# A change to a kernel

A Trainium2 kernel in Tile for eight cores. Each change is traced through the code before it is run; then its result is given, and at the end why.

## The inputs

From the reference program:

~~~python
kernel_name = 'mk_audio_tower_d2_tok_audfeat1024_r4_413e8f'
~~~

The reference program's inputs, by name, type and shape, before any split over the cores:

~~~text
x: bfloat16 [8, 128, 256]
L0_tok_W: bfloat16 [256, 128]
L0_tok_b: bfloat16 [256]
L0_attn_Wq: bfloat16 [256, 256]
L0_attn_Wk: bfloat16 [256, 256]
L0_attn_Wv: bfloat16 [256, 256]
L0_attn_Wo: bfloat16 [256, 256]
L0_attn_bo: bfloat16 [256]
L0_ffn_gate_w: bfloat16 [8, 256]
L0_ffn_gate_b: bfloat16 [8]
L0_ffn_w1: bfloat16 [8, 256, 1024]
L0_ffn_b1: bfloat16 [8, 1024]
L0_ffn_w2: bfloat16 [8, 1024, 256]
L0_ffn_b2: bfloat16 [8, 256]
L1_attn_ln_gamma: bfloat16 [256]
L1_attn_ln_beta: bfloat16 [256]
L1_attn_Wq: bfloat16 [256, 256]
L1_attn_bq: bfloat16 [256]
L1_attn_Wk: bfloat16 [256, 256]
L1_attn_bk: bfloat16 [256]
L1_attn_Wv: bfloat16 [256, 256]
L1_attn_bv: bfloat16 [256]
L1_attn_Wo: bfloat16 [256, 256]
L1_attn_bo: bfloat16 [256]
L1_attn_mu: bfloat16 [1, 1, 1, 1]
L1_ffn_weight: bfloat16 [256, 256]
L1_ffn_bias: bfloat16 [256]
~~~

## The kernel

This version passes the check below.

~~~python
import contextlib
import math
import concourse.bass as bass
import concourse.tile as tile
from concourse import mybir
F32 = mybir.dt.float32
BF = mybir.dt.bfloat16
I32 = mybir.dt.int32
ACT = mybir.ActivationFunctionType
ALU = mybir.AluOpType
AX = mybir.AxisListType
D = 256
T = 256
H = 16
E = 8
HID = 1024
LIMIT = 60.0
LN_EXP_SET = "natural_log_exp_and_others"
def input_shard_spec():
    return {"x": (("core_a", "core_b", "hbm"), None, None)}
def kernel(tc, ins, outs):
    nc = tc.nc
    groups = [list(range(8))]
    out = outs[0]
    with contextlib.ExitStack() as es:
        cp = es.enter_context(tc.sbuf_pool(name="const", bufs=1))
        wk = es.enter_context(tc.sbuf_pool(name="work", bufs=2))
        pa = es.enter_context(tc.psum_pool(name="pa", bufs=4))
        pb = es.enter_context(tc.psum_pool(name="pb", bufs=2))
        def PA(shape, dt=F32, name="pA"):
            return pa.tile(shape, dt, tag="A", name=name)
        def PB(shape, dt=F32, name="pB"):
            return pb.tile(shape, dt, tag="B", name=name)
        x_sb = cp.tile([128, T], BF, name="x_sb")
        nc.sync.dma_start(out=x_sb[:], in_=ins["x"][0, :, :])
        tokw = cp.tile([128, 2, 128], BF, name="tokw")
        nc.scalar.dma_start(out=tokw[:], in_=ins["L0_tok_W"][:, :].rearrange("(c p) k -> p c k", p=128))
        raw = {}
        def load_w(nm, eng):
            t = cp.tile([128, 2, D], BF, name="raw_" + nm)
            eng.dma_start(out=t[:], in_=ins[nm][:, :].rearrange("(c p) k -> p c k", p=128))
            raw[nm] = t
        load_w("L0_attn_Wq", nc.sync)
        tokb = cp.tile([1, D], BF, name="tokb")
        nc.scalar.dma_start(out=tokb[:], in_=ins["L0_tok_b"][:].unsqueeze(0))
        for nm in ("L0_attn_Wk", "L0_attn_Wv", "L0_attn_Wo"):
            load_w(nm, nc.sync)
        def load_row(nm):
            t = cp.tile([1, D], BF, name="row_" + nm)
            nc.sync.dma_start(out=t[:], in_=ins[nm][:].unsqueeze(0))
            return t
        bo0 = load_row("L0_attn_bo")
        for nm in ("L1_attn_Wq", "L1_attn_Wk", "L1_attn_Wv", "L1_attn_Wo"):
            load_w(nm, nc.sync)
        gw = cp.tile([8, D], BF, name="gw")
        nc.sync.dma_start(out=gw[:], in_=ins["L0_ffn_gate_w"][:, :])
        gb = cp.tile([128, E], BF, name="gb")
        nc.sync.dma_start(out=gb[:], in_=ins["L0_ffn_gate_b"][:].unsqueeze(0).to_broadcast([128, E]))
        vrows = cp.tile([10, 128], BF, name="vrows")
        for i, nm in enumerate(("L1_attn_ln_gamma", "L1_attn_ln_beta", "L1_attn_bq", "L1_attn_bk", "L1_attn_bv")):
            nc.sync.dma_start(out=vrows[2 * i:2 * i + 2, :], in_=ins[nm][:].rearrange("(c p) -> c p", p=128))
        bo1 = load_row("L1_attn_bo")
        b2 = cp.tile([8, D], BF, name="b2")
        nc.sync.dma_start(out=b2[:], in_=ins["L0_ffn_b2"][:, :])
        b1r = cp.tile([64, 128], BF, name="b1r")
        nc.sync.dma_start(out=b1r[:], in_=ins["L0_ffn_b1"][:, :].rearrange("e (c p) -> (e c) p", p=128))
        w1 = []
        w2 = []
        for e in range(E):
            t = cp.tile([128, 2, HID], BF, name=f"w1_{e}")
            nc.sync.dma_start(out=t[:], in_=ins["L0_ffn_w1"][e, :, :].rearrange("(c p) h -> p c h", p=128))
            w1.append(t)
            t = cp.tile([128, 8, D], BF, name=f"w2_{e}")
            nc.sync.dma_start(out=t[:], in_=ins["L0_ffn_w2"][e, :, :].rearrange("(c p) o -> p c o", p=128))
            w2.append(t)
        load_w("L1_ffn_weight", nc.sync)
        nmu = cp.tile([128, 1], BF, name="nmu")
        nc.sync.dma_start(out=nmu[:], in_=ins["L1_attn_mu"][0, 0, 0, :].unsqueeze(0).to_broadcast([128, 1]))
        ffb = cp.tile([128, D], BF, name="ffb")
        nc.sync.dma_start(out=ffb[:], in_=ins["L1_ffn_bias"][:].unsqueeze(0).to_broadcast([128, D]))
        nc.scalar.preload_act_table_set(LN_EXP_SET)
        idb = cp.tile([128, 128], BF, name="idb")
        nc.gpsimd.memset(idb[:].bitcast(F32), 0.0)
        nc.gpsimd.affine_select(out=idb[:], in_=idb[:], compare_op=ALU.not_equal, fill=1.0, base=0,
                                pattern=[[-1, 128]], channel_multiplier=1)
        idf = cp.tile([128, 128], F32, name="idf")
        nc.gpsimd.tensor_copy(idf[:], idb[:])
        dec = cp.tile([128, T], F32, name="dec")
        nc.vector.memset(dec[:], 0.9)
        eps1 = cp.tile([128, 1], F32, name="eps1")
        nc.vector.memset(eps1[:], 1e-5)
        eps2 = cp.tile([128, 1], F32, name="eps2")
        nc.vector.memset(eps2[:], 1e-11)
        ln05 = cp.tile([128, 1], F32, name="ln05")
        nc.vector.memset(ln05[:], math.log(0.05))
        ones1 = cp.tile([1, 128], BF, name="ones1")
        nc.vector.memset(ones1[:], 1.0)
        twenty = cp.tile([1, 128], BF, name="twenty")
        nc.vector.memset(twenty[:], 20.0)
        def zeros(shape, name, eng):
            t = cp.tile(shape, BF, name=name)
            n = 1
            for s in shape[1:]:
                n *= s
            eng.memset(t[:].bitcast(F32), 0.0)
            return t
        cmask = cp.tile([128, 128], BF, name="cmask")
        nc.gpsimd.memset(cmask[:], 1.0)
        nc.gpsimd.affine_select(out=cmask[:], in_=cmask[:], compare_op=ALU.is_ge, fill=0.0, base=0,
                                pattern=[[1, 128]], channel_multiplier=-1)
        par = cp.tile([128, 2], F32, name="par")
        nc.gpsimd.memset(par[:], 0.0)
        for j in range(4):
            nc.gpsimd.memset(par[32 * j:32 * j + 16, 0:1], 1.0)
        nc.gpsimd.tensor_scalar(par[:, 1:2], par[:, 0:1], -1.0, 1.0, ALU.mult, ALU.add)
        vext = [cp.tile([128, 2, H, 17], BF, name=f"vext{i}") for i in range(2)]
        for i in range(2):
            nc.gpsimd.memset(vext[i][:, :, :, 16:17], 1.0)
        hsel = cp.tile([128, 8], F32, name="hsel")
        nc.gpsimd.memset(hsel[:], 1.0)
        nc.gpsimd.affine_select(out=hsel[:], in_=hsel[:], compare_op=ALU.is_ge, fill=0.0, base=0,
                                pattern=[[-16, 8]], channel_multiplier=1)
        nc.gpsimd.affine_select(out=hsel[:], in_=hsel[:], compare_op=ALU.is_ge, fill=0.0, base=15,
                                pattern=[[16, 8]], channel_multiplier=-1)
        mneg0 = zeros([128, 4, 128], "mneg0", nc.gpsimd)
        nc.gpsimd.affine_select(out=mneg0[:], in_=mneg0[:], compare_op=ALU.is_ge, fill=-1e30, base=0,
                                pattern=[[0, 4], [-1, 128]], channel_multiplier=1)
        mneg1 = zeros([128, 2, 256], "mneg1", nc.gpsimd)
        nc.gpsimd.affine_select(out=mneg1[:], in_=mneg1[:], compare_op=ALU.is_ge, fill=-1e30, base=128,
                                pattern=[[0, 2], [-1, 256]], channel_multiplier=1)
        mrow = cp.tile([128, 1], F32, name="mrow")
        nc.gpsimd.tensor_copy(mrow[:], idf[:, 16:17])
        for j in range(1, 4):
            nc.gpsimd.tensor_tensor(mrow[:], mrow[:], idf[:, 32 * j + 16:32 * j + 17], ALU.add)
        msel = zeros([128, 2, H, 32], "msel", nc.gpsimd)
        ones1f = cp.tile([1, 128], F32, name="ones1f")
        nc.gpsimd.memset(ones1f[:], 1.0)
        x10 = wk.tile([128, 2], F32, name="x10")
        nc.vector.tensor_scalar(x10[:, 0:1], x_sb[:, 0:1], 10.0, None, ALU.mult)
        nc.vector.tensor_scalar(x10[:, 1:2], x_sb[:, T - 1:T], 10.0, None, ALU.mult)
        zf = wk.tile([128, T], F32, name="zf")
        zb = wk.tile([128, T], F32, name="zb")
        nc.vector.tensor_tensor_scan(zf[:], dec[:], x_sb[:], x10[:, 0:1], ALU.mult, ALU.add)
        nc.vector.tensor_tensor_scan(zb[:, ::-1], dec[:], x_sb[:, ::-1], x10[:, 1:2], ALU.mult, ALU.add)
        z = wk.tile([128, T], BF, name="z")
        nc.vector.tensor_tensor(z[:], zf[:], zb[:], ALU.add)
        tokwT = cp.tile([128, D], BF, name="tokwT")
        ps = PA([128, 2, 128], BF)
        for c in range(2):
            nc.tensor.transpose(ps[:, c, :], tokw[:, c, :], idb[:])
        nc.scalar.copy(tokwT[:], ps[:].rearrange("p c k -> p (c k)"))
        h0 = cp.tile([128, 2, D], F32, name="h0")
        ph = [PA([128, D], name=f"ph{t}") for t in range(2)]
        for t in range(2):
            nc.tensor.matmul(ph[t][:], lhsT=twenty[:], rhs=tokb[:], start=True, stop=False)
            nc.tensor.matmul(ph[t][:], lhsT=z[:, t * 128:(t + 1) * 128], rhs=tokwT[:], start=False, stop=True)
        def wT(nm, dst, eng, pad=False, scale=None):
            r = raw[nm]
            ps = PA([128, 2, D], BF, name="psw")
            for k in range(2):
                for c in range(2):
                    nc.tensor.transpose(ps[:, k, c * 128:(c + 1) * 128], r[:, c, k * 128:(k + 1) * 128], idb[:])
            if pad:
                d, s = dst[:, :, :, 0:16], ps[:].rearrange("p k (h d) -> p k h d", d=16)
            else:
                d, s = dst[:], ps[:]
            if eng is nc.vector:
                nc.vector.tensor_scalar(d, s, 1.0 if scale is None else scale, None, ALU.mult)
            elif scale is None:
                nc.scalar.copy(d, s)
            else:
                nc.scalar.mul(d, s, scale)
            return dst
        def layernorm(hs, e_scale, e_bias, dt=BF, lnb=0.0):
            st = wk.tile([128, 2, 6], F32, name="st")
            mv = wk.tile([128, 2, 2], F32, name="mv")
            for t in range(2):
                nc.vector.bn_stats(out=st[:, t, :], in_=hs[t])
            for t in range(2):
                nc.vector.bn_aggr(out=mv[:, t, :], in_=st[:, t, :])
            rs = wk.tile([128, 2], F32, name="rs")
            rl = wk.tile([128, 2], F32, name="rl")
            nc.scalar.activation(rl[:], mv[:, :, 1], ACT.Ln, bias=e_bias, scale=e_scale)
            nc.scalar.activation(rs[:], rl[:], ACT.Exp, scale=-0.5, bias=lnb)
            nb = wk.tile([128, 1], F32, name="nb")
            nc.vector.scalar_tensor_tensor(nb[:], mv[:, 1, 0:1], -1.0, rs[:, 1:2], ALU.mult, ALU.mult)
            xn = [wk.tile([128, D], dt, name=f"xn{t}") for t in range(2)]
            nc.vector.tensor_scalar(xn[0][:], hs[0], mv[:, 0, 0:1], rs[:, 0:1], ALU.subtract, ALU.mult)
            nc.scalar.activation(xn[1][:], hs[1], ACT.Identity, bias=nb[:], scale=rs[:, 1:2])
            return xn
        def transpose_x(xn, dt=BF):
            idn = idb if dt == BF else idf
            xT = wk.tile([128, 2, T], dt, name="xT" if dt == BF else "xTf")
            for t in range(2):
                ps = PA([128, 2, 128], dt, name="psx")
                for c in range(2):
                    nc.tensor.transpose(ps[:, c, :], xn[t][:, c * 128:(c + 1) * 128], idn[:])
                if t == 0:
                    nc.vector.tensor_copy(xT[:, :, 0:128], ps[:])
                else:
                    nc.scalar.copy(xT[:, :, 128:256], ps[:])
            return xT
        def values(li, xT, wv, eng):
            pv = PA([128, 2, D], name="pv")
            vp = vext[li]
            for t in range(2):
                for k in range(2):
                    nc.tensor.matmul(pv[:, t, :], lhsT=xT[:, k, t * 128:(t + 1) * 128], rhs=wv[:, k, :],
                                     start=(k == 0), stop=(k == 1))
            d = vp[:, :, :, 0:16]
            s = pv[:].rearrange("p t (h d) -> p t h d", d=16)
            if eng is nc.vector:
                nc.vector.tensor_copy(d, s)
            else:
                nc.scalar.copy(d, s)
            return vp
        class Attend:
            def __init__(self, vp):
                self.vp = vp
                self.num = [PA([128, H, 17], name=f"num{t}") for t in range(2)]
                self.first = [True, True]
            def add(self, hh, kc, t, p):
                nc.tensor.matmul(self.num[t][:, hh, :], lhsT=p, rhs=self.vp[:, kc, hh, :],
                                 start=self.first[t], stop=True, skip_group_check=True)
                self.first[t] = False
        def attn_output(li, h, att, wo, bo):
            po = [PA([128, D], name=f"po{t}") for t in range(2)]
            for t in range(2):
                nc.tensor.matmul(po[t][:], lhsT=idf[:], rhs=h[:, t, :], start=True, stop=False)
                nc.tensor.matmul(po[t][:], lhsT=ones1[:], rhs=bo[:], start=False, stop=False)
            hn = cp.tile([128, 2, D], F32, name=f"h_attn{li}")
            rr = [wk.tile([128, H, 1], F32, name=f"rr{t}") for t in range(2)]
            aN = [wk.tile([128, H, 16], BF, name=f"aN{t}") for t in range(2)]
            aT = wk.tile([128, 2, T], BF, name="aT")
            for t in range(2):
                nc.vector.reciprocal(rr[t][:], att.num[t][:, :, 16:17])
                nc.vector.tensor_tensor(aN[t][:], att.num[t][:, :, 0:16], rr[t][:].to_broadcast([128, H, 16]), ALU.mult)
                pt = PB([128, 2, 128], BF, name="paT")
                for c in range(2):
                    nc.tensor.transpose(pt[:, c, :], aN[t][:].rearrange("p h d -> p (h d)")[:, c * 128:(c + 1) * 128], idb[:])
                nc.scalar.copy(aT[:, :, t * 128:(t + 1) * 128], pt[:])
                for c in range(2):
                    nc.tensor.matmul(po[t][:], lhsT=aT[:, c, t * 128:(t + 1) * 128], rhs=wo[:, c, :],
                                     start=False, stop=(c == 1))
            return po, hn
        def save(po, hn):
            for t in range(2):
                nc.scalar.copy(hn[:, t, :], po[t][:])
        def qk(xT, wq, wk_, bq, bk):
            qT1 = wk.tile([128, 2, T], BF, name="qT1")
            kTp = [wk.tile([128, 2, T], BF, name=f"kTp{i}") for i in range(2)]
            pk = PB([128, 2, 512], name="pk")
            pq = [PA([128, T], name=f"pq{c}") for c in range(2)]
            for c in range(2):
                for ps, w in ((pk[:, c, 0:T], wk_), (pq[c][:], wq)):
                    for k in range(2):
                        nc.tensor.matmul(ps, lhsT=w[:, k, c * 128:(c + 1) * 128], rhs=xT[:, k, :],
                                         start=(k == 0), stop=(k == 1))
                if bq is None:
                    nc.scalar.copy(qT1[:, c, :], pq[c][:])
                    for pr in range(2):
                        nc.vector.tensor_scalar(kTp[pr][:, c, :], pk[:, c, 0:T], par[:, pr:pr + 1], None, ALU.mult)
                else:
                    nc.scalar.activation(qT1[:, c, :], pq[c][:], ACT.Identity, bias=bq[:, c:c + 1])
                    for pr in range(2):
                        nc.vector.tensor_scalar(kTp[pr][:, c, :], pk[:, c, 0:T], bk[:, c:c + 1], par[:, pr:pr + 1],
                                                ALU.add, ALU.mult)
            return qT1, kTp
        wq0 = cp.tile([128, 2, D], BF, name="wq0")
        wk0 = cp.tile([128, 2, D], BF, name="wk0")
        wv0 = cp.tile([128, 2, D], BF, name="wv0")
        wo0 = cp.tile([128, 2, D], BF, name="wo0")
        wT("L0_attn_Wk", wk0, nc.scalar)
        wT("L0_attn_Wq", wq0, nc.scalar, scale=0.25)
        wT("L0_attn_Wv", wv0, nc.scalar)
        xT = transpose_x(layernorm([ph[0][:], ph[1][:]], 0.05 * 0.05, eps1[:], lnb=ln05[:]))
        for t in range(2):
            nc.scalar.mul(h0[:, t, :], ph[t][:], 0.05)
        qT1, kTp = qk(xT, wq0, wk0, None, None)
        vp = values(0, xT, wv0, nc.scalar)
        wT("L0_attn_Wo", wo0, nc.scalar)
        gwT = cp.tile([128, 2, E], BF, name="gwT")
        ps = PA([128, 2, E], BF)
        for c in range(2):
            nc.tensor.transpose(ps[:, c, :], gw[:, c * 128:(c + 1) * 128], idb[0:8, 0:8])
        nc.scalar.copy(gwT[:], ps[:])
        b1T = cp.tile([128, 64], F32, name="b1T")
        ps = PA([128, 64], BF)
        nc.tensor.transpose(ps[:], b1r[:], idb[0:64, 0:64])
        nc.scalar.copy(b1T[:], ps[:])
        wq1 = cp.tile([128, 2, D], BF, name="wq1")
        wk1 = cp.tile([128, 2, D], BF, name="wk1")
        wv1 = cp.tile([128, 2, D], BF, name="wv1")
        wo1 = cp.tile([128, 2, D], BF, name="wo1")
        wT("L1_attn_Wq", wq1, nc.scalar)
        wT("L1_attn_Wk", wk1, nc.scalar)
        wT("L1_attn_Wv", wv1, nc.scalar)
        wT("L1_attn_Wo", wo1, nc.scalar)
        att = Attend(vp)
        Pn = []
        for kc, c, jp in ((1, 0, 0), (1, 0, 1), (0, 0, 0), (0, 0, 1), (0, 1, 0), (0, 1, 1)):
            q0 = 128 * kc
            ng = 2 if kc else 1
            s = PB([128, 2, 2 * ng, T - q0], name="sT")
            for ci in range(ng):
                for pr in range(2):
                    for b in range(2):
                        r = 32 * (2 * jp + b)
                        nc.tensor.matmul(s[:, b, 2 * ci + pr, :], lhsT=kTp[pr][r:r + 32, c + ci, kc * 128:(kc + 1) * 128],
                                         rhs=qT1[r:r + 32, c + ci, q0:T], start=True, stop=True)
            p = cp.tile([128, 2, 2 * ng, T - q0], BF, name=f"P0_{kc}{c}{jp}", tag=f"P{len(Pn)}")
            Pn.append(p)
            nc.scalar.activation(p[:], s[:], ACT.Exp)
            for b in range(2):
                nc.vector.tensor_tensor(p[:, b, :, 0:128], p[:, b, :, 0:128],
                                        cmask[:].unsqueeze(1).to_broadcast([128, 2 * ng, 128]), ALU.mult)
            for ci in range(ng):
                for b in range(2):
                    for pr in range(2):
                        for t in range(kc, 2):
                            att.add(2 * (4 * (c + ci) + 2 * jp + b) + pr, kc, t,
                                    p[:, b, 2 * ci + pr, (t - kc) * 128:(t - kc) * 128 + 128])
        amq = wk.tile([128, 3, 2], F32, name="amq")
        nc.vector.tensor_reduce(amq[:, 0, :], qT1[:], AX.X, ALU.max, apply_absolute_value=True)
        nc.vector.tensor_reduce(amq[:, 1, :], kTp[0][:], AX.X, ALU.max, apply_absolute_value=True)
        nc.vector.tensor_reduce(amq[:, 2, :], kTp[1][:], AX.X, ALU.max, apply_absolute_value=True)
        nc.vector.tensor_tensor(amq[:, 1, :], amq[:, 1, :], amq[:, 2, :], ALU.add)
        nc.vector.tensor_tensor(amq[:, 0, :], amq[:, 0, :], amq[:, 1, :], ALU.mult)
        pbd = PA([1, 2, 8], name="pbd")
        for c in range(2):
            nc.tensor.matmul(pbd[:, c, :], lhsT=amq[:, 0, c:c + 1], rhs=hsel[:], start=True, stop=True)
        bnd = wk.tile([1, 1], F32, name="bnd")
        nc.vector.tensor_reduce(bnd[:], pbd[:], AX.XY, ALU.max)
        flag = cp.tile([1, 1], I32, name="flag")
        nc.vector.tensor_scalar(flag[:], bnd[:], LIMIT, None, ALU.is_gt)
        unsafe = nc.values_load(flag[:], engines=[mybir.EngineType.PE, mybir.EngineType.Activation, mybir.EngineType.DVE],
                                min_val=0, max_val=1, skip_runtime_bounds_check_because="a comparison yields 0 or 1")
        def with_row_max():
            wqp = cp.tile([128, 2, H, 32], BF, name="wqp")
            wkp = cp.tile([128, 2, H, 32], BF, name="wkp")
            for d, w in ((wqp, wq0), (wkp, wk0)):
                nc.vector.memset(d[:], 0.0)
                nc.vector.tensor_copy(d[:, :, :, 0:16], w[:].rearrange("p k (h d) -> p k h d", d=16))
            wqf = wqp[:].rearrange("p k h r -> p k (h r)")
            wkf = wkp[:].rearrange("p k h r -> p k (h r)")
            pq = PB([128, 4, T], name="pq")
            pk = PB([128, 4, T], name="pk")
            qT = wk.tile([128, 4, T], BF, name="qT")
            kT = wk.tile([128, 4, T], BF, name="kT")
            for gp in range(2):
                for ps, w in ((pq, wqf), (pk, wkf)):
                    for g in (2 * gp, 2 * gp + 1):
                        for k in range(2):
                            nc.tensor.matmul(ps[:, g, :], lhsT=w[:, k, g * 128:(g + 1) * 128], rhs=xT[:, k, :],
                                             start=(k == 0), stop=(k == 1))
                sl = slice(2 * gp, 2 * gp + 2)
                nc.scalar.copy(qT[:, sl, :], pq[:, sl, :])
                nc.vector.tensor_scalar(kT[:, sl, :], pk[:, sl, :], mrow[:], None, ALU.add)
            m = wk.tile([128, 2, H], F32, name="m")
            for gg in range(2):
                for jp in range(2):
                    s = PB([128, 2, 2, 256], name="s1")
                    for b in range(2):
                        nc.tensor.matmul(s[:, b, :, :], lhsT=idb[:], rhs=mneg1[:], start=True, stop=True)
                    for gi in range(2):
                        for b in range(2):
                            r = 32 * (2 * jp + b)
                            nc.tensor.matmul(s[:, b, gi, :], lhsT=qT[r:r + 32, 2 * gg + gi, 128:256],
                                             rhs=kT[r:r + 32, 2 * gg + gi, :],
                                             start=False, stop=True, skip_group_check=True)
                    nc.vector.tensor_reduce(
                        m[:, 1, :].rearrange("p (g j) -> p j g", j=4)[:, 2 * jp:2 * jp + 2, 2 * gg:2 * gg + 2],
                        s[:], AX.X, ALU.max)
            for jp in range(2):
                s = PB([128, 2, 4, 128], name="s0")
                for b in range(2):
                    nc.tensor.matmul(s[:, b, :, :], lhsT=idb[:], rhs=mneg0[:], start=True, stop=True)
                for g in range(4):
                    for b in range(2):
                        r = 32 * (2 * jp + b)
                        nc.tensor.matmul(s[:, b, g, :], lhsT=qT[r:r + 32, g, 0:128], rhs=kT[r:r + 32, g, 0:128],
                                         start=False, stop=True, skip_group_check=True)
                nc.vector.tensor_reduce(m[:, 0, :].rearrange("p (g j) -> p j g", j=4)[:, 2 * jp:2 * jp + 2, :],
                                        s[:], AX.X, ALU.max)
            nc.vector.tensor_scalar(msel[:, :, :, 16], m[:], -1.0, None, ALU.mult)
            pq2 = PB([128, 4, T], name="pq2")
            qm = wk.tile([128, 4, T], BF, name="qm")
            for gp in range(2):
                for g in (2 * gp, 2 * gp + 1):
                    for k in range(2):
                        nc.tensor.matmul(pq2[:, g, :], lhsT=wqf[:, k, g * 128:(g + 1) * 128], rhs=xT[:, k, :],
                                         start=(k == 0), stop=(k == 1))
                    for t in range(2):
                        nc.tensor.matmul(pq2[:, g, t * 128:(t + 1) * 128],
                                         lhsT=msel[:, t, :, :].rearrange("p h r -> p (h r)")[:, g * 128:(g + 1) * 128],
                                         rhs=idb[:], start=False, stop=True, skip_group_check=True)
                sl = slice(2 * gp, 2 * gp + 2)
                if gp == 0:
                    nc.scalar.copy(qm[:, sl, :], pq2[:, sl, :])
                else:
                    nc.vector.tensor_copy(qm[:, sl, :], pq2[:, sl, :])
            P = {}
            P0n = []
            def scores0(kc, gg, jp):
                q0 = 128 * kc
                nq = T - q0
                ng = 512 // nq
                s = PB([128, 2, ng, nq], name="sT")
                for gi in range(ng):
                    for b in range(2):
                        r = 32 * (2 * jp + b)
                        g = ng * gg + gi
                        nc.tensor.matmul(s[:, b, gi, :], lhsT=kT[r:r + 32, g, kc * 128:(kc + 1) * 128],
                                         rhs=qm[r:r + 32, g, q0:T], start=True, stop=True)
                p = cp.tile([128, 2, ng, nq], BF, name=f"P0_{kc}{gg}{jp}", tag=f"P{len(P0n)}")
                P0n.append(1)
                nc.scalar.activation(p[:], s[:], ACT.Exp)
                for b in range(2):
                    nc.vector.tensor_tensor(p[:, b, :, 0:128], p[:, b, :, 0:128],
                                            cmask[:].unsqueeze(1).to_broadcast([128, ng, 128]), ALU.mult)
                    for gi in range(ng):
                        P[(4 * (ng * gg + gi) + 2 * jp + b, kc)] = p[:, b, gi, :]
            att.first = [True, True]
            for args in ((1, 0, 0), (1, 0, 1), (0, 0, 0), (0, 0, 1), (0, 1, 0), (0, 1, 1)):
                scores0(*args)
            for hh, kc in P:
                for t in range(kc, 2):
                    att.add(hh, kc, t, P[(hh, kc)][:, (t - kc) * 128:(t - kc) * 128 + 128])
        with tc.If(unsafe > 0):
            with_row_max()
        po, h1 = attn_output(0, h0, att, wo0, bo0)
        xn = layernorm([po[0][:], po[1][:]], 1.0, eps1[:])
        save(po, h1)
        xT = transpose_x(xn)
        pl = PA([128, 2, E], name="pl")
        for t in range(2):
            for k in range(2):
                nc.tensor.matmul(pl[:, t, :], lhsT=xT[:, k, t * 128:(t + 1) * 128], rhs=gwT[:, k, :], start=(k == 0), stop=(k == 1))
        lg = wk.tile([128, 2, E], F32, name="lg")
        gate = cp.tile([128, 2, E], F32, name="gate")
        top = wk.tile([128, 2, 8], F32, name="top")
        nm = wk.tile([128, 2], F32, name="nm")
        ssum = wk.tile([128, 2], F32, name="ssum")
        for t in range(2):
            nc.vector.tensor_tensor(lg[:, t, :], pl[:, t, :], gb[:], ALU.add)
            nc.vector.max(out=top[:, t, :], in_=lg[:, t, :])
            nc.vector.tensor_scalar(nm[:, t:t + 1], top[:, t, 0:1], -1.0, None, ALU.mult)
            nc.scalar.activation(gate[:, t, :], lg[:, t, :], ACT.Exp, bias=nm[:, t:t + 1], accum_out=ssum[:, t:t + 1])
            nc.vector.reciprocal(ssum[:, t:t + 1], ssum[:, t:t + 1])
            nc.vector.tensor_scalar(lg[:, t, :], lg[:, t, :], top[:, t, 1:2], ssum[:, t:t + 1], ALU.is_ge, ALU.mult)
            nc.vector.tensor_tensor(gate[:, t, :], gate[:, t, :], lg[:, t, :], ALU.mult)
        gTp = PA([8, T], name="gTp")
        for t in range(2):
            nc.tensor.transpose(gTp[:, t * 128:(t + 1) * 128], gate[:, t, :], idf[:])
        gT = wk.tile([8, T], BF, name="gT")
        nc.vector.tensor_copy(gT[:], gTp[:])
        pb2 = PA([128, 2, D], name="pb2")
        acc = cp.tile([128, 2, D], F32, name="acc")
        for t in range(2):
            nc.tensor.matmul(pb2[:, t, :], lhsT=gT[:, t * 128:(t + 1) * 128], rhs=b2[:], start=True, stop=True)
            nc.vector.tensor_tensor(acc[:, t, :], pb2[:, t, :], h1[:, t, :], ALU.add)
        def amax_scalar(src, axis, name):
            am = wk.tile([128, 1], F32, name="am")
            nc.vector.tensor_reduce(am[:], src, axis, ALU.max, apply_absolute_value=True)
            pt = PA([1, 128], name="pt")
            nc.tensor.transpose(pt[:], am[:], idf[:])
            a1 = cp.tile([1, 1], F32, name="am1" + name)
            nc.vector.tensor_reduce(a1[:], pt[:], AX.X, ALU.max)
            return a1
        def scale_of(a1, name):
            sc = cp.tile([1, 2], F32, name="sc" + name)
            nc.vector.tensor_scalar(sc[:, 0:1], a1[:], 1e-12, None, ALU.max)
            nc.vector.reciprocal(sc[:, 0:1], sc[:, 0:1])
            nc.vector.tensor_scalar(sc[:, 0:1], sc[:, 0:1], 448.0, 448.0, ALU.mult, ALU.min)
            nc.vector.reciprocal(sc[:, 1:2], sc[:, 0:1])
            return sc
        def bcast(sc, n, name):
            pp = PA([128, n], name="pp")
            nc.tensor.matmul(pp[:], lhsT=ones1f[:], rhs=sc, start=True, stop=True)
            r = cp.tile([128, n], F32, name="bc" + name)
            nc.vector.tensor_copy(r[:], pp[:])
            return r
        def quant(eng, dst, src, sc, shp, name):
            a = wk.tile(shp, F32, name="qa" + name)
            eng.tensor_scalar(a[:], src, sc, 448.0, ALU.mult, ALU.min)
            mm = wk.tile(shp, F32, name="qm_" + name)
            eng.tensor_scalar(mm[:].bitcast(I32), a[:].bitcast(I32), 0x7F800000, None, ALU.bitwise_and)
            eng.tensor_scalar(mm[:], mm[:], 2.0 ** -6, 1.5 * 2.0 ** 20, ALU.max, ALU.mult)
            eng.scalar_tensor_tensor(a[:], a[:], -448.0, mm[:], ALU.max, ALU.add)
            eng.tensor_tensor(dst, a[:], mm[:], ALU.subtract)
        prep = {}
        def prep1():
            vcp = PA([128, 10], BF)
            nc.tensor.transpose(vcp[:], vrows[:], idb[0:10, 0:10])
            vc = cp.tile([128, 10], F32, name="vc")
            nc.vector.tensor_copy(vc[:], vcp[:])
            betab = cp.tile([128, 2], BF, name="betab")
            nc.vector.tensor_copy(betab[:], vc[:, 2:4])
            nmuf = cp.tile([128, 1], F32, name="nmuf")
            nc.vector.tensor_scalar(nmuf[:], nmu[:], -1.0, None, ALU.mult)
            prep["nmuf"] = nmuf
            pc = PA([128, 3, 2], name="pc")
            for i, w in enumerate((wq1, wk1, wv1)):
                for c in range(2):
                    for k in range(2):
                        nc.tensor.matmul(pc[:, i, c:c + 1], lhsT=w[:, k, c * 128:(c + 1) * 128], rhs=betab[:, k:k + 1],
                                         start=(k == 0), stop=(k == 1))
            bcol = cp.tile([128, 3, 2], F32, name="bcol")
            nc.vector.tensor_tensor(bcol[:], pc[:], vc[:, 4:10].rearrange("p (i c) -> p i c", c=2), ALU.add)
            nc.vector.tensor_scalar(bcol[:, 0, :], bcol[:, 0, :], 0.25, None, ALU.mult)
            prep["bcol"] = bcol
            vbb = cp.tile([128, 2], BF, name="vbb")
            nc.vector.tensor_copy(vbb[:], bcol[:, 2, :])
            pr = PA([1, D], name="pr")
            for c in range(2):
                nc.tensor.matmul(pr[:], lhsT=vbb[:, c:c + 1], rhs=wo1[:, c, :], start=(c == 0), stop=(c == 1))
            bo1b = cp.tile([1, D], BF, name="bo1b")
            nc.vector.tensor_tensor(bo1b[:], pr[:], bo1[:], ALU.add)
            prep["bo1"] = bo1b
            for k in range(2):
                nc.gpsimd.tensor_scalar(wq1[:, k, :], wq1[:, k, :], vc[:, k:k + 1], 0.25, ALU.mult, ALU.mult)
                nc.gpsimd.tensor_scalar(wk1[:, k, :], wk1[:, k, :], vc[:, k:k + 1], 1.0, ALU.mult, ALU.mult)
                nc.gpsimd.tensor_scalar(wv1[:, k, :], wv1[:, k, :], vc[:, k:k + 1], 1.0, ALU.mult, ALU.mult)
        def prep2():
            wf = raw["L1_ffn_weight"]
            wsc = scale_of(amax_scalar(wf[:], AX.XY, "w"), "w")
            wscb = bcast(wsc[:], 2, "w")
            wfq = cp.tile([128, 2, D], BF, name="wfq")
            quant(nc.vector, wfq[:], wf[:], wscb[:, 0:1], [128, 2, D], "w")
            raw["wfq"] = wfq
            wfT = cp.tile([128, 2, D], BF, name="wfT")
            wT("wfq", wfT, nc.scalar)
            prep["wscb"] = wscb
            prep["wfT"] = wfT
        for e in range(E):
            hT = wk.tile([128, 8, T], BF, name="hT")
            for i in range(4):
                phid = PA([128, 2, T], name="phid")
                for c2 in range(2):
                    c = 2 * i + c2
                    for k in range(2):
                        nc.tensor.matmul(phid[:, c2, :], lhsT=w1[e][:, k, c * 128:(c + 1) * 128], rhs=xT[:, k, :],
                                         start=(k == 0), stop=(k == 1))
                    bc_ = b1T[:, e * 8 + c:e * 8 + c + 1]
                    if i % 2 == 0:
                        nc.scalar.activation(hT[:, c, :], phid[:, c2, :], ACT.Relu, bias=bc_)
                    else:
                        nc.vector.tensor_scalar(hT[:, c, :], phid[:, c2, :], bc_, 0.0, ALU.add, ALU.max)
            py = PA([128, 2, D], name="py")
            for t in range(2):
                for c in range(8):
                    nc.tensor.matmul(py[:, t, :], lhsT=hT[:, c, t * 128:(t + 1) * 128], rhs=w2[e][:, c, :],
                                     start=(c == 0), stop=(c == 7))
            for t in range(2):
                nc.vector.scalar_tensor_tensor(acc[:, t, :], py[:, t, :], gate[:, t, e:e + 1], acc[:, t, :], ALU.mult, ALU.add)
            if e == 1:
                prep1()
            if e == 3:
                prep2()
        h2 = acc
        xT = transpose_x(layernorm([h2[:, 0, :], h2[:, 1, :]], 1.0 + 1e-6, eps2[:]))
        bcol = prep["bcol"]
        qT1, kTp = qk(xT, wq1, wk1, bcol[:, 0, :], bcol[:, 1, :])
        vp = values(1, xT, wv1, nc.vector)
        P = {}
        def scores1(c, kc, jp):
            s = PB([128, 2, 2, T], name="sU")
            for pr in range(2):
                for b in range(2):
                    r = 32 * (2 * jp + b)
                    nc.tensor.matmul(s[:, b, pr, :], lhsT=kTp[pr][r:r + 32, c, kc * 128:(kc + 1) * 128],
                                     rhs=qT1[r:r + 32, c, :], start=True, stop=True)
            return s
        order = [(c, kc, jp) for c in range(2) for kc in range(2) for jp in range(2)]
        pt = {}
        for key in order:
            s = scores1(*key)
            p = cp.tile([128, 2, 2, T], BF, name="P1_%d%d%d" % key, tag=f"P{len(pt)}")
            nc.scalar.activation(p[:], s[:], ACT.Exp)
            pt[key] = p
        att = Attend(vp)
        for key in order:
            c, kc, jp = key
            s = scores1(*key)
            sg = wk.tile([128, 2, 2, T], BF, name="sg")
            sig = nc.scalar.activation(sg[:], s[:], ACT.Sigmoid, bias=prep["nmuf"][:])
            p = pt[key]
            nc.vector.tensor_tensor(p[:], p[:], sg[:], ALU.mult)
            for b in range(2):
                for pr in range(2):
                    for t in range(2):
                        att.add(2 * (4 * c + 2 * jp + b) + pr, kc, t, p[:, b, pr, t * 128:(t + 1) * 128])
        with tc.issue_after(sig.ins):
            nc.scalar.preload_act_table_set(LN_EXP_SET)
        po, h3 = attn_output(1, h2, att, wo1, prep["bo1"])
        xn = layernorm([po[0][:], po[1][:]], 1.0, eps1[:], F32)
        am = wk.tile([128, 2], F32, name="am2")
        for t in range(2):
            nc.vector.tensor_reduce(am[:, t:t + 1], xn[t][:], AX.X, ALU.max, apply_absolute_value=True)
        amx = wk.tile([128, 1], F32, name="amx")
        nc.vector.tensor_tensor(amx[:], am[:, 0:1], am[:, 1:2], ALU.max)
        pam = PA([128, 128], name="pam")
        nc.tensor.matmul(pam[:], lhsT=amx[:].to_broadcast([128, 128]), rhs=idf[:], start=True, stop=True)
        a2 = cp.tile([128, 1], F32, name="a2")
        nc.vector.tensor_reduce(a2[:], pam[:], AX.X, ALU.max)
        every = cp.tile([128, 8], F32, name="every")
        with tc.collective(replica_groups=groups, shared_outs=[every[:]], sems=1) as cc:
            (recv,) = cc.sems
            inc = cc.remote_dma_broadcast_einops(every[:], a2[:], remote_sem=recv, repeat="R p f -> S p (R f)")
            cc.wait_inc(recv, inc, acquire=[every[:]])
        save(po, h3)
        rb = cp.tile([128, 2, D], F32, name="rb")
        nc.gpsimd.tensor_tensor(rb[:], h3[:], ffb[:].unsqueeze(1).to_broadcast([128, 2, D]), ALU.add)
        xT4 = [wk.tile([128, 2, 128], F32, name=f"xT4_{t}") for t in range(2)]
        for t in range(2):
            ps = PB([128, 2, 128], F32, name="psx")
            for c in range(2):
                nc.tensor.transpose(ps[:, c, :], xn[t][:, c * 128:(c + 1) * 128], idf[:])
            if t == 0:
                nc.vector.tensor_scalar(xT4[t][:], ps[:], 448.0, None, ALU.mult)
            else:
                nc.scalar.mul(xT4[t][:], ps[:], 448.0)
        sx = cp.tile([128, 3], F32, name="sx")
        nc.vector.tensor_reduce(sx[:, 0:1], every[:], AX.X, ALU.max)
        nc.vector.tensor_scalar(sx[:, 0:1], sx[:, 0:1], 1.0, None, ALU.max)
        nc.vector.reciprocal(sx[:, 1:2], sx[:, 0:1])
        wscb, wfT = prep["wscb"], prep["wfT"]
        nc.gpsimd.tensor_scalar(sx[:, 2:3], sx[:, 0:1], 1.0 / 448.0, wscb[:, 1:2], ALU.mult, ALU.mult)
        xq = [wk.tile([128, 2, 128], BF, name=f"xq{t}") for t in range(2)]
        for t, eng in ((0, nc.vector), (1, nc.vector)):
            quant(eng, xq[t][:], xT4[t][:], sx[:, 1:2], [128, 2, 128], f"x{t}")
        mine = cp.tile([128, 2, D], BF, name="mine")
        allo = cp.tile([128, 8, 2 * D], BF, name="allo")
        for t in range(2):
            pf = PA([128, D], name="pf")
            for k in range(2):
                nc.tensor.matmul(pf[:], lhsT=xq[t][:, k, :], rhs=wfT[:, k, :], start=(k == 0), stop=(k == 1))
            nc.vector.scalar_tensor_tensor(mine[:, t, :], pf[:], sx[:, 2:3], rb[:, t, :], ALU.mult, ALU.add)
        with tc.collective(replica_groups=groups, shared_outs=[allo[:]], sems=1) as cc:
            (recv,) = cc.sems
            inc = cc.remote_dma_broadcast_einops(allo[:], mine[:].rearrange("p t d -> p (t d)"), remote_sem=recv,
                                                 repeat="R p f -> S p R f")
            cc.wait_inc(recv, inc, acquire=[allo[:]])
        for t in range(2):
            eng = nc.sync if t == 0 else nc.scalar
            eng.dma_start(out=out[:, t * 128:(t + 1) * 128, :].rearrange("b p d -> p b d"),
                          in_=allo[:, :, t * D:(t + 1) * D])
~~~

## The check

Each version is built for the chip and then run in the instruction-level simulator with its race detector on. The run must end, and the outputs must be finite and agree with the reference within bounds. A version can fail by a data race, a semaphore race, a deadlock, NaN or inf, wrong values, a read of memory that it has not written, or a refusal by the build. The simulator fills memory that was never written with NaN and refuses most reads of bytes that still belong to an earlier tile. Tile gives a tile its slot at its first write; tiles of one tag take their slots in the order in which the code first writes them, while other ready work may be reordered; a deadlock over slots is found when the kernel is built. The race detector takes semaphore waits and drains, with what follows from them, as order. Queue order serves between TensorE's matmuls and transposes, except in the row-tile case below; on another engine it does not order a compute instruction's write after an earlier compute instruction's read, whatever the distance. It also counts as data races, when nothing orders them, two engines on one PSUM bank and 32-partition quadrant, reads included; two matmuls from different row tiles of one tiling mode into one bank and quadrant; and two Pool instructions in which different Q7 cores both read or both write the same 16 partitions, the cores being counted from each operand's start partition. A wait on an engine's compute instruction covers its earlier compute instructions. Most reads of SBUF or PSUM bytes last written under another tensor's name are refused, padding included.

## Change 1, to the kernel above

~~~diff
--- before.py
+++ after.py
@@ -40,44 +40,44 @@
             t = cp.tile([128, 2, D], BF, name="raw_" + nm)
             eng.dma_start(out=t[:], in_=ins[nm][:, :].rearrange("(c p) k -> p c k", p=128))
             raw[nm] = t
-        load_w("L0_attn_Wq", nc.sync)
+        load_w("L0_attn_Wk", nc.sync)
         tokb = cp.tile([1, D], BF, name="tokb")
         nc.scalar.dma_start(out=tokb[:], in_=ins["L0_tok_b"][:].unsqueeze(0))
-        for nm in ("L0_attn_Wk", "L0_attn_Wv", "L0_attn_Wo"):
-            load_w(nm, nc.sync)
-        def load_row(nm):
-            t = cp.tile([1, D], BF, name="row_" + nm)
-            nc.sync.dma_start(out=t[:], in_=ins[nm][:].unsqueeze(0))
+        load_w("L0_attn_Wq", nc.sync)
+        load_w("L0_attn_Wv", nc.sync)
+        def load(shape, src, name):
+            t = cp.tile(shape, BF, name=name)
+            nc.sync.dma_start(out=t[:], in_=src)
             return t
-        bo0 = load_row("L0_attn_bo")
-        for nm in ("L1_attn_Wq", "L1_attn_Wk", "L1_attn_Wv", "L1_attn_Wo"):
-            load_w(nm, nc.sync)
-        gw = cp.tile([8, D], BF, name="gw")
-        nc.sync.dma_start(out=gw[:], in_=ins["L0_ffn_gate_w"][:, :])
-        gb = cp.tile([128, E], BF, name="gb")
-        nc.sync.dma_start(out=gb[:], in_=ins["L0_ffn_gate_b"][:].unsqueeze(0).to_broadcast([128, E]))
+        w1 = []
+        w2 = []
+        def load_expert(e):
+            w1.append(load([128, 2, HID], ins["L0_ffn_w1"][e, :, :].rearrange("(c p) h -> p c h", p=128), f"w1_{e}"))
+            w2.append(load([128, 8, D], ins["L0_ffn_w2"][e, :, :].rearrange("(c p) o -> p c o", p=128), f"w2_{e}"))
+        load_w("L0_attn_Wo", nc.sync)
+        load_expert(0)
+        gw = load([8, D], ins["L0_ffn_gate_w"][:, :], "gw")
+        b1r = load([64, 128], ins["L0_ffn_b1"][:, :].rearrange("e (c p) -> (e c) p", p=128), "b1r")
+        bo0 = load([1, D], ins["L0_attn_bo"][:].unsqueeze(0), "bo0")
+        load_expert(1)
+        gb = load([128, E], ins["L0_ffn_gate_b"][:].unsqueeze(0).to_broadcast([128, E]), "gb")
+        b2 = load([8, D], ins["L0_ffn_b2"][:, :], "b2")
+        load_w("L1_attn_Wq", nc.sync)
+        load_w("L1_attn_Wk", nc.sync)
+        load_expert(2)
+        load_w("L1_attn_Wv", nc.sync)
+        load_w("L1_attn_Wo", nc.sync)
+        load_w("L1_ffn_weight", nc.sync)
+        load_expert(3)
         vrows = cp.tile([10, 128], BF, name="vrows")
         for i, nm in enumerate(("L1_attn_ln_gamma", "L1_attn_ln_beta", "L1_attn_bq", "L1_attn_bk", "L1_attn_bv")):
             nc.sync.dma_start(out=vrows[2 * i:2 * i + 2, :], in_=ins[nm][:].rearrange("(c p) -> c p", p=128))
-        bo1 = load_row("L1_attn_bo")
-        b2 = cp.tile([8, D], BF, name="b2")
-        nc.sync.dma_start(out=b2[:], in_=ins["L0_ffn_b2"][:, :])
-        b1r = cp.tile([64, 128], BF, name="b1r")
-        nc.sync.dma_start(out=b1r[:], in_=ins["L0_ffn_b1"][:, :].rearrange("e (c p) -> (e c) p", p=128))
-        w1 = []
-        w2 = []
-        for e in range(E):
-            t = cp.tile([128, 2, HID], BF, name=f"w1_{e}")
-            nc.sync.dma_start(out=t[:], in_=ins["L0_ffn_w1"][e, :, :].rearrange("(c p) h -> p c h", p=128))
-            w1.append(t)
-            t = cp.tile([128, 8, D], BF, name=f"w2_{e}")
-            nc.sync.dma_start(out=t[:], in_=ins["L0_ffn_w2"][e, :, :].rearrange("(c p) o -> p c o", p=128))
-            w2.append(t)
-        load_w("L1_ffn_weight", nc.sync)
-        nmu = cp.tile([128, 1], BF, name="nmu")
-        nc.sync.dma_start(out=nmu[:], in_=ins["L1_attn_mu"][0, 0, 0, :].unsqueeze(0).to_broadcast([128, 1]))
-        ffb = cp.tile([128, D], BF, name="ffb")
-        nc.sync.dma_start(out=ffb[:], in_=ins["L1_ffn_bias"][:].unsqueeze(0).to_broadcast([128, D]))
+        load_expert(4)
+        bo1 = load([1, D], ins["L1_attn_bo"][:].unsqueeze(0), "bo1")
+        nmu = load([128, 1], ins["L1_attn_mu"][0, 0, 0, :].unsqueeze(0).to_broadcast([128, 1]), "nmu")
+        ffb = load([128, D], ins["L1_ffn_bias"][:].unsqueeze(0).to_broadcast([128, D]), "ffb")
+        for e in range(5, E):
+            load_expert(e)
         nc.scalar.preload_act_table_set(LN_EXP_SET)
         idb = cp.tile([128, 128], BF, name="idb")
         nc.gpsimd.memset(idb[:].bitcast(F32), 0.0)
@@ -220,14 +220,15 @@
                 self.num = [PA([128, H, 17], name=f"num{t}") for t in range(2)]
                 self.first = [True, True]
             def add(self, hh, kc, t, p):
-                nc.tensor.matmul(self.num[t][:, hh, :], lhsT=p, rhs=self.vp[:, kc, hh, :],
-                                 start=self.first[t], stop=True, skip_group_check=True)
+                self.last = nc.tensor.matmul(self.num[t][:, hh, :], lhsT=p, rhs=self.vp[:, kc, hh, :],
+                                             start=self.first[t], stop=True, skip_group_check=True)
                 self.first[t] = False
         def attn_output(li, h, att, wo, bo):
             po = [PA([128, D], name=f"po{t}") for t in range(2)]
-            for t in range(2):
-                nc.tensor.matmul(po[t][:], lhsT=idf[:], rhs=h[:, t, :], start=True, stop=False)
-                nc.tensor.matmul(po[t][:], lhsT=ones1[:], rhs=bo[:], start=False, stop=False)
+            with tc.issue_after(att.last.ins):
+                for t in range(2):
+                    nc.tensor.matmul(po[t][:], lhsT=idf[:], rhs=h[:, t, :], start=True, stop=False)
+                    nc.tensor.matmul(po[t][:], lhsT=ones1[:], rhs=bo[:], start=False, stop=False)
             hn = cp.tile([128, 2, D], F32, name=f"h_attn{li}")
             rr = [wk.tile([128, H, 1], F32, name=f"rr{t}") for t in range(2)]
             aN = [wk.tile([128, H, 16], BF, name=f"aN{t}") for t in range(2)]
@@ -278,24 +279,6 @@
             nc.scalar.mul(h0[:, t, :], ph[t][:], 0.05)
         qT1, kTp = qk(xT, wq0, wk0, None, None)
         vp = values(0, xT, wv0, nc.scalar)
-        wT("L0_attn_Wo", wo0, nc.scalar)
-        gwT = cp.tile([128, 2, E], BF, name="gwT")
-        ps = PA([128, 2, E], BF)
-        for c in range(2):
-            nc.tensor.transpose(ps[:, c, :], gw[:, c * 128:(c + 1) * 128], idb[0:8, 0:8])
-        nc.scalar.copy(gwT[:], ps[:])
-        b1T = cp.tile([128, 64], F32, name="b1T")
-        ps = PA([128, 64], BF)
-        nc.tensor.transpose(ps[:], b1r[:], idb[0:64, 0:64])
-        nc.scalar.copy(b1T[:], ps[:])
-        wq1 = cp.tile([128, 2, D], BF, name="wq1")
-        wk1 = cp.tile([128, 2, D], BF, name="wk1")
-        wv1 = cp.tile([128, 2, D], BF, name="wv1")
-        wo1 = cp.tile([128, 2, D], BF, name="wo1")
-        wT("L1_attn_Wq", wq1, nc.scalar)
-        wT("L1_attn_Wk", wk1, nc.scalar)
-        wT("L1_attn_Wv", wv1, nc.scalar)
-        wT("L1_attn_Wo", wo1, nc.scalar)
         att = Attend(vp)
         Pn = []
         for kc, c, jp in ((1, 0, 0), (1, 0, 1), (0, 0, 0), (0, 0, 1), (0, 1, 0), (0, 1, 1)):
@@ -310,7 +293,7 @@
                                          rhs=qT1[r:r + 32, c + ci, q0:T], start=True, stop=True)
             p = cp.tile([128, 2, 2 * ng, T - q0], BF, name=f"P0_{kc}{c}{jp}", tag=f"P{len(Pn)}")
             Pn.append(p)
-            nc.scalar.activation(p[:], s[:], ACT.Exp)
+            last_exp = nc.scalar.activation(p[:], s[:], ACT.Exp)
             for b in range(2):
                 nc.vector.tensor_tensor(p[:, b, :, 0:128], p[:, b, :, 0:128],
                                         cmask[:].unsqueeze(1).to_broadcast([128, 2 * ng, 128]), ALU.mult)
@@ -320,6 +303,16 @@
                         for t in range(kc, 2):
                             att.add(2 * (4 * (c + ci) + 2 * jp + b) + pr, kc, t,
                                     p[:, b, 2 * ci + pr, (t - kc) * 128:(t - kc) * 128 + 128])
+        wT("L0_attn_Wo", wo0, nc.vector)
+        gwT = cp.tile([128, 2, E], BF, name="gwT")
+        ps = PA([128, 2, E], BF)
+        for c in range(2):
+            nc.tensor.transpose(ps[:, c, :], gw[:, c * 128:(c + 1) * 128], idb[0:8, 0:8])
+        nc.vector.tensor_copy(gwT[:], ps[:])
+        b1T = cp.tile([128, 64], F32, name="b1T")
+        ps = PA([128, 64], BF)
+        nc.tensor.transpose(ps[:], b1r[:], idb[0:64, 0:64])
+        nc.vector.tensor_copy(b1T[:], ps[:])
         amq = wk.tile([128, 3, 2], F32, name="amq")
         nc.vector.tensor_reduce(amq[:, 0, :], qT1[:], AX.X, ALU.max, apply_absolute_value=True)
         nc.vector.tensor_reduce(amq[:, 1, :], kTp[0][:], AX.X, ALU.max, apply_absolute_value=True)
@@ -333,8 +326,9 @@
         nc.vector.tensor_reduce(bnd[:], pbd[:], AX.XY, ALU.max)
         flag = cp.tile([1, 1], I32, name="flag")
         nc.vector.tensor_scalar(flag[:], bnd[:], LIMIT, None, ALU.is_gt)
-        unsafe = nc.values_load(flag[:], engines=[mybir.EngineType.PE, mybir.EngineType.Activation, mybir.EngineType.DVE],
-                                min_val=0, max_val=1, skip_runtime_bounds_check_because="a comparison yields 0 or 1")
+        with tc.issue_after(last_exp.ins), tc.issue_after(att.last.ins):
+            unsafe = nc.values_load(flag[:], engines=[mybir.EngineType.PE, mybir.EngineType.Activation, mybir.EngineType.DVE],
+                                    min_val=0, max_val=1, skip_runtime_bounds_check_because="a comparison yields 0 or 1")
         def with_row_max():
             wqp = cp.tile([128, 2, H, 32], BF, name="wqp")
             wkp = cp.tile([128, 2, H, 32], BF, name="wkp")
@@ -426,8 +420,10 @@
             for hh, kc in P:
                 for t in range(kc, 2):
                     att.add(hh, kc, t, P[(hh, kc)][:, (t - kc) * 128:(t - kc) * 128 + 128])
+        last = att.last
         with tc.If(unsafe > 0):
             with_row_max()
+        att.last = last
         po, h1 = attn_output(0, h0, att, wo0, bo0)
         xn = layernorm([po[0][:], po[1][:]], 1.0, eps1[:])
         save(po, h1)
@@ -484,10 +480,22 @@
             a = wk.tile(shp, F32, name="qa" + name)
             eng.tensor_scalar(a[:], src, sc, 448.0, ALU.mult, ALU.min)
             mm = wk.tile(shp, F32, name="qm_" + name)
-            eng.tensor_scalar(mm[:].bitcast(I32), a[:].bitcast(I32), 0x7F800000, None, ALU.bitwise_and)
+            nc.vector.tensor_scalar(mm[:].bitcast(I32), a[:].bitcast(I32), 0x7F800000, None, ALU.bitwise_and)
             eng.tensor_scalar(mm[:], mm[:], 2.0 ** -6, 1.5 * 2.0 ** 20, ALU.max, ALU.mult)
-            eng.scalar_tensor_tensor(a[:], a[:], -448.0, mm[:], ALU.max, ALU.add)
+            if eng is nc.vector:
+                eng.scalar_tensor_tensor(a[:], a[:], -448.0, mm[:], ALU.max, ALU.add)
+            else:
+                eng.tensor_scalar(a[:], a[:], -448.0, None, ALU.max)
+                eng.tensor_tensor(a[:], a[:], mm[:], ALU.add)
             eng.tensor_tensor(dst, a[:], mm[:], ALU.subtract)
+        wq1 = cp.tile([128, 2, D], BF, name="wq1")
+        wk1 = cp.tile([128, 2, D], BF, name="wk1")
+        wv1 = cp.tile([128, 2, D], BF, name="wv1")
+        wo1 = cp.tile([128, 2, D], BF, name="wo1")
+        wT("L1_attn_Wq", wq1, nc.scalar)
+        wT("L1_attn_Wk", wk1, nc.scalar)
+        wT("L1_attn_Wv", wv1, nc.scalar)
+        wT("L1_attn_Wo", wo1, nc.scalar)
         prep = {}
         def prep1():
             vcp = PA([128, 10], BF)
@@ -526,11 +534,12 @@
             wsc = scale_of(amax_scalar(wf[:], AX.XY, "w"), "w")
             wscb = bcast(wsc[:], 2, "w")
             wfq = cp.tile([128, 2, D], BF, name="wfq")
-            quant(nc.vector, wfq[:], wf[:], wscb[:, 0:1], [128, 2, D], "w")
+            quant(nc.gpsimd, wfq[:], wf[:], wscb[:, 0:1], [128, 2, D], "w")
             raw["wfq"] = wfq
+            prep["wscb"] = wscb
+        def prep3():
             wfT = cp.tile([128, 2, D], BF, name="wfT")
             wT("wfq", wfT, nc.scalar)
-            prep["wscb"] = wscb
             prep["wfT"] = wfT
         for e in range(E):
             hT = wk.tile([128, 8, T], BF, name="hT")
@@ -546,17 +555,19 @@
                         nc.scalar.activation(hT[:, c, :], phid[:, c2, :], ACT.Relu, bias=bc_)
                     else:
                         nc.vector.tensor_scalar(hT[:, c, :], phid[:, c2, :], bc_, 0.0, ALU.add, ALU.max)
-            py = PA([128, 2, D], name="py")
+            py = PB([128, 2, D], name="py")
             for t in range(2):
                 for c in range(8):
                     nc.tensor.matmul(py[:, t, :], lhsT=hT[:, c, t * 128:(t + 1) * 128], rhs=w2[e][:, c, :],
                                      start=(c == 0), stop=(c == 7))
             for t in range(2):
                 nc.vector.scalar_tensor_tensor(acc[:, t, :], py[:, t, :], gate[:, t, e:e + 1], acc[:, t, :], ALU.mult, ALU.add)
-            if e == 1:
+            if e == 2:
+                prep2()
+            if e == 4:
                 prep1()
-            if e == 3:
-                prep2()
+            if e == 6:
+                prep3()
         h2 = acc
         xT = transpose_x(layernorm([h2[:, 0, :], h2[:, 1, :]], 1.0 + 1e-6, eps2[:]))
         bcol = prep["bcol"]
~~~

### Trace

1. The diff, in order.
 - Loads: `raw_L0_attn_Wk` now goes first. `load` and `load_expert` replace the separate load blocks, with the same shapes and sources. `row_*` tiles become `bo0` and `bo1`.
 - `Attend.add` keeps `self.last`. The first `po` matmuls (tag A) go under `tc.issue_after(att.last.ins)`.
 - The Wo, gate, b1 and L1 weight transposes leave their place before `Attend`. The first three return after the score loop with DVE evacuation.
 - `last_exp` is kept, `values_load` gets two order edges, and `att.last` is saved across the `If`.
 - `quant` gains a Pool path.
 - The L1 transposes (tag A) now stand before the expert loop.
 - `prep2` is split into `prep2` and `prep3`. The calls move to e = 2 (prep2), 4 (prep1) and 6 (prep3).
 - `py` moves from tag A to tag B.

2. Is any input lost or renamed without its readers? Experts 0, 1, 2, 3, 4 and then `range(5, E)` = 5, 6, 7 append in index order, so `w1[e]` and `w2[e]` match e. The raw set is L0 Wk, Wq, Wv, Wo, L1 Wq, Wk, Wv, Wo and `L1_ffn_weight`, nine as before. `gw, b1r, bo0, gb, b2, vrows, bo1, nmu, ffb` are all made before use. Could the shared variable `t` in `load` make tiles share one slot at `bufs=1`? Each call passes its own name, and `load_w` already keeps nine simultaneously live tiles from one variable `t` with distinct names. All new names are distinct. Growth in SBUF is zero.

3. DMA overlap: every load writes its own tile. The five `vrows` loads write rows 0-1 through 8-9, disjoint. The consumers wait on completion through tile dependencies, so issue order decides only time.

4. Slots of tag A, four of one bank each. `pv` is read by `values(0, ...)`. The first score trip (kc=1, c=0, jp=0) has t only 1, so `num1` is first written there. The trip (0,0,0) first writes `num0`. Two banks then stay held through the `If` to `aN`. Next come `psw` for Wo (2·256·2 B = 1024 B), the gate `ps`, the b1 `ps` and `pbd`. Each has a reader of its own (DVE copies, `tensor_reduce`) that needs no later tag-A tile, so they turn over in the two free banks. Then `po0` and `po1` take two. `num` is released by `reciprocal` and `tensor_tensor`, neither of which waits for a later tag-A tile, and the `paT` tiles are tag B. `psx` follows in the freed banks. No cycle of slots.

5. Are the removed transposes needed by something that stayed early? `wo0` is first read in `attn_output(0, ...)`, `gwT` at `pl`, `b1T` in the expert loop, all later. `wq1, wk1, wv1, wo1` are read first in `prep1` (e = 4), after their new `wT` calls. The `with_row_max` body reads only `wq0`, `wk0`, `xT`, `kTp`-independent tiles and `att`. Nothing is read unwritten.

6. New operands on DVE: `wT(..., nc.vector)` takes `scale=None`, so it multiplies bf16 PSUM by 1.0 into bf16 SBUF. The PSUM page allows VectorE reads of any dtype. `gwT` and `b1T` are copies with one PSUM input each. DVE and PE on one bank are separated by the RAW dependence and the slot release.

7. Could `issue_after` close a loop? `values_load` on PE goes behind `att.last`, the (0,1,1) add. On Activation it goes behind `last_exp`, the exp of that same trip. Neither producer depends on `flag`; they depend on scores and masks. `flag` depends on `qT1`, `kTp` and `pbd`, none of which depends on the load. All edges point forward. The `po` matmuls go behind `att.last`: inside the `If`, `att.add` overwrites `att.last`, and `att.last = last` restores the one from before. The edge therefore starts outside the branch. For layer 1 a new `Attend` sets its own `last`, and `po` feeds no earlier add. Closed.

8. Is `num` still right if the branch runs? `att.first = [True, True]` restarts both banks with a start on the first add. The reader in `attn_output` follows the `If`. The saved Python handle changes no data dependency.

9. `py` in tag B: the slot is 4096 B, two banks, and `py` is 2·256·4 = 2048 B, inside the first bank. t=0 accumulates c = 0..7, finishing before t=1 issues its start, and the PSUM page says a start clears bits but not data. So `py[:,0,:]` survives. Two tag-B slots: at e=0 the previous owners are `paT` tiles read by `nc.scalar.copy`; at e=4 the slot came from e=2, read by DVE into `acc`; at e=7 from e=5. Row tiles: `py` uses all 128 rows while score tiles use 32. The handover goes through a reader of the earlier tile, which waited for its matmuls. After the loop, `pk` and later `sU` wait for DVE's reads of `py`. Closed by the release.

10. `quant(nc.gpsimd, ...)`: src `wf` bf16 SBUF, `wscb` is an SBUF copy of `pp`, `a` and `mm` are fp32 SBUF, and dst `wfq` is bf16 SBUF. Pool touches no PSUM. The integer mask stays on `nc.vector`. Pool's `scalar_tensor_tensor` is replaced by `max` with −448 and then `add`, giving max(a,−448)+mm with the same single fp32 rounding, then `subtract`. Example: a = 100 gives mm = 64·1.5·2^20, spacing 2^(6−3) = 8, so it rounds to 104 either way (100 is a tie between 96 and 104, to even in both). The GPSIMD page says the ordinary elementwise path computes in fp32.

11. Races in that chain: Pool writes `a`, DVE reads `a` and writes `mm`, Pool rewrites both. Each is a tracked RAW or WAR between engines. On Pool every operand starts at partition 0 over 128, so core k meets only its own 16 partitions; neighbouring Pool instructions share that mapping. The `wq1` scaling by Pool at e = 4 follows the `pc` matmul reads by WAR.

12. Prep order: `prep2` at e=2 sets `raw["wfq"]` and `wscb`. `prep1` at 4 sets `nmuf`, `bcol` and `bo1`. `prep3` at 6 reads `wfq` and sets `wfT`. All keys exist before `bcol = prep["bcol"]` and `wscb, wfT = ...`. Tag A there holds `pt`, then `pp`; `pp` waits on DVE `scale_of`, which needs only `pt`. `phid` of e=3 comes behind it and nothing earlier needs it. `prep3`'s `psw` waits on Pool, which needs no PSUM slot. Closed.

13. Weighing: no fault was found. The riskiest new access is the Pool path of `quant`, whose operands are all SBUF and whose mask remains on `nc.vector`. Next is `py` in the slots of the score tiles, closed by the readers that release each slot. A residual doubt is whether the builder takes every op pair on Pool, such as mult with min; the Trainium skill does not say. The forecast is a pass.

Verdict before the run: it passes the check (chance of passing: 86 in 100).

### Result

The version passed the check.

## Why change 1 passed

A near version was refused by the build:

~~~text
AssertionError: tensor_scalar on nc.gpsimd: op0=bitwise_and and op1=bypass must each be one of bypass, add, subtract, mult, max, min, is_equal, is_gt, is_ge, is_le, is_lt, the Pool engine's TENSOR_SCALAR op set (neuron-cc: NCC_IXCG966 "Instruction engine check failed (Pool)"; a bit-vector op pair is a Vector-engine-only form there, NCC_IBIR766). not_equal and the bit-vector ops run on nc.vector.tensor_scalar; divide, pow, mod and abs_max on neither engine's tensor_scalar
~~~

From that version to this one:

~~~diff
--- before.py
+++ after.py
@@ -481,7 +481,11 @@
             eng.tensor_scalar(a[:], src, sc, 448.0, ALU.mult, ALU.min)
             mm = wk.tile(shp, F32, name="qm_" + name)
-            eng.tensor_scalar(mm[:].bitcast(I32), a[:].bitcast(I32), 0x7F800000, None, ALU.bitwise_and)
+            nc.vector.tensor_scalar(mm[:].bitcast(I32), a[:].bitcast(I32), 0x7F800000, None, ALU.bitwise_and)
             eng.tensor_scalar(mm[:], mm[:], 2.0 ** -6, 1.5 * 2.0 ** 20, ALU.max, ALU.mult)
-            eng.scalar_tensor_tensor(a[:], a[:], -448.0, mm[:], ALU.max, ALU.add)
+            if eng is nc.vector:
+                eng.scalar_tensor_tensor(a[:], a[:], -448.0, mm[:], ALU.max, ALU.add)
+            else:
+                eng.tensor_scalar(a[:], a[:], -448.0, None, ALU.max)
+                eng.tensor_tensor(a[:], a[:], mm[:], ALU.add)
             eng.tensor_tensor(dst, a[:], mm[:], ALU.subtract)
         wq1 = cp.tile([128, 2, D], BF, name="wq1")
~~~

The change sends the weight quantisation to Pool with `quant(nc.gpsimd, wfq[:], wf[:], wscb[:, 0:1], ...)`. It could most easily have broken in the body of `quant`, which was written for the Vector engine. The near version left `eng.tensor_scalar(mm[:].bitcast(I32), a[:].bitcast(I32), 0x7F800000, None, ALU.bitwise_and)`, so with `eng` = `nc.gpsimd` the build refused it: `op0=bitwise_and` is outside the Pool TENSOR_SCALAR set. The rule comes from the message.

In this version that line names `nc.vector`. The other Pool `tensor_scalar` pairs in `quant` are mult/min, max/mult and max/bypass, all in the printed list. The else-branch also replaces `scalar_tensor_tensor` by `tensor_scalar` max and `tensor_tensor` add. Whether the old form would be refused on Pool is not run, since the build stopped at the mask first. The split keeps max(a, -448) + mm, with the add and subtract still separate roundings. Pool's operands `wf`, `wscb`, `a`, `mm` and `wfq` are SBUF tiles, and the handovers between Pool and DVE are tile dependencies.

The other risks close too. `py` in tag B fits one bank of a two-bank slot. The order edges on `values_load` start at work that does not need `flag`. `att.last = last` makes the later edge start outside the branch.

On a chip. No chip run of this version is shown, and a pass in the simulator leaves that open.

The trace in hindsight. The forecast was right. The deciding point, that the mask stays on `nc.vector`, is noted in step 10, which does not give the op-set rule behind it. Step 13's doubt, "op pairs on Pool, such as mult with min", is settled: the message lists both ops, and the build accepted them.

On the slots of `py`, step 9 stands: the `prep` functions take only tag A, so the expert loop's tag B holds only `py`, and the two `paT` tiles of `attn_output` are the owners before it. Step 10 has one false statement, "it rounds to 104 either way": with spacing 8, 100/8 = 12.5 goes to the even 12, giving 96. Both forms give 96, so its conclusion that they agree holds.

To carry over. When a helper written for `nc.vector` is first called with `nc.gpsimd`, check each `tensor_scalar` op it issues against the Pool TENSOR_SCALAR set, bit-vector ops first, and check that every operand is in SBUF.
